# A change to a kernel

A Trainium2 kernel in raw Bass. Each change is traced through the code before it is run; then its result is given, and at the end why.

## The inputs

The reference program's inputs, by name, type and shape:

~~~text
x: float32 [32, 128, 128]
ctx_768: float32 [32, 77, 96]
g_xattn: float32 [1]
g_ffn: float32 [1]
L0_xattn_norm_g: float32 [128]
L0_xattn_norm_b: float32 [128]
L0_xattn_tnorm_g: float32 [96]
L0_xattn_tnorm_b: float32 [96]
L0_xattn_Wq: float32 [128, 128]
L0_xattn_bq: float32 [128]
L0_xattn_Wk: float32 [96, 128]
L0_xattn_bk: float32 [128]
L0_xattn_Wv: float32 [96, 128]
L0_xattn_bv: float32 [128]
L0_ffn_w_router: float32 [128, 8]
L0_ffn_w1: float32 [8, 128, 128]
L0_ffn_w2: float32 [8, 128, 128]
~~~

## The kernel

This version passes the check below. Parts that the changes do not touch are left out, as marked.

~~~python
from contextlib import ExitStack
import concourse.bass as bass
from concourse import mybir
ALU = mybir.AluOpType
ACT = mybir.ActivationFunctionType
AX = mybir.AxisListType
F32 = mybir.dt.float32
F32R = mybir.dt.float32r
BF16 = mybir.dt.bfloat16
F16 = mybir.dt.float16
U32 = mybir.dt.uint32
G = 4
PARTS = 3
TERMS = PARTS * PARTS
HEADS_S1 = [(0, 6), (6, 12), (12, 16)]
CH = 4
SLOTS = 4
EPS = 1e-5
def landed(s, par, dmas=1):
    return dmas * (8 * (s - par) + 16)
# ... lines 21 to 31 stand in the diff
def ab_order(step, tiles):
# ... lines 33 to 41 stand in the diff
GATE = ["index", "diff", "idx_f", "eq1", "eq2", "den", "p1", "p2", "g1", "g2", "gates"]
def flamingo_kernel(nc, x, ctx, g_xattn, g_ffn, norm_g, norm_b, tnorm_g, tnorm_b,
                    Wq, bq, Wk, bk, Wv, bv, w_router, w1, w2, out):
    B, T, D = x.shape
    N, L = ctx.shape[1:]
    E = w_router.shape[1]
    H = 16
    HD = D // H
    S = B // G
    GT = G * T
    QR = TERMS * HD
    MR = QR + PARTS
    NC = H // CH
    VC = HD * PARTS + 1
    SCALE = float(HD) ** -0.5
    GATE_CUTS = (0, 2, 5, E)
# ... lines 58 to 61 left out
    gates_dram = nc.dram_tensor("gates_scratch", [2, E, G, T], F32, kind="Internal").ap()
    with ExitStack() as stack:
        def sb(name, shape, dt=F32):
            return stack.enter_context(nc.sbuf_tensor(name, shape, dt))
        def sem(name):
            return stack.enter_context(nc.semaphore(name))
# ... lines 68 to 72 left out
        neg_half = sb("neg_half", [128, G])
# ... lines 74 to 88 left out
        NG, NB_, BQ, BK, TG, TB, GX, GF, BQS = range(9)
        def col(i, n=128):
            return vec[0:n, i:i + 1]
        x_sb = sb("x_sb", [T, 2, G, D])
        ctx_sb = sb("ctx_sb", [N, 2, G, L])
        x_res = sb("x_res", [T, 2, G, D])
        x_st = sb("x_st", [T, G, 6])
# ... lines 96 to 102 stand in the diff
        cnT = sb("cnT", [L + 1, G * N])
        q32 = sb("q32", [D, GT])
        k32 = sb("k32", [D, G * N])
# ... lines 106 to 109 left out
        q_parts = sb("q_parts", [D, PARTS, GT], BF16)
        k_parts = sb("k_parts", [D, PARTS, G * N], BF16)
        qs = sb("qs", [MR, 2, H, GT], BF16)
        ks = sb("ks", [MR, 2, H, G * N], BF16)
        vs = sb("vs", [N, 2, G, H, VC], BF16)
# ... lines 115 to 134 left out
        index = sb("index", [T, G, E], U32)
        gt = sb("gt", [T, 8, G])
        gate_s = sb("gate_s", [T, 2, G])
# ... lines 138 to 144 stand in the diff
        hs = sb("hs", [D, 2, GT])
        y_out = sb("y_out", [T, 2, G, D])
# ... lines 147 to 152 left out
        bank_ab = [ps("ab_0"), ps("ab_1")]
# ... lines 154 to 159 left out
        stats_d, norm_d, norm_p = sem("stats_d"), sem("norm_d"), sem("norm_p")
        split_q, split_k, split_v = sem("split_q"), sem("split_k"), sem("split_v")
        q_stacked, k_stacked = sems("q_stacked", 2), sems("k_stacked", 2)
        ones_in = sem("ones_in")
        max_d = sem("max_d")
        m_in = sems("m_in", G)
        s2_ready = sem("s2_ready")
        hi_done, p_done, lo_done = sem("hi_done"), sem("p_done"), sem("lo_done")
        pv_done = sem("pv_done")
        post_d, post_p = sem("post_d"), sem("post_p")
# ... lines 170 to 176 stand in the diff
        held_apart = sem("held_apart")
        block = stack.enter_context(nc.Block())
        def apart(eng):
            eng.sem_inc(held_apart, 1)
# ... lines 181 to 188 left out
        def steps(eng, step, tail):
# ... lines 190 to 193 left out
                step(2 * pair, 0, loop=True)
                step(2 * pair + 1, 1, loop=True)
# ... lines 196 to 216 stand in the diff
        def _(sp):
            def load(s, par, loop=False):
                if loop or s >= 2:
                    sp.wait_ge(norm_d, at(NORM, s - 2, "x_normed"))
                    apart(sp)
                sp.dma_start(ctx_sb[:, par], ctx_v[s]).then_inc(ctx_in[par], 16)
                sp.dma_start(x_sb[:, par], x_v[s]).then_inc(x_in[par], 16)
            def load_rows(s, par, loop=False):
                if loop or s >= 2:
# ... lines 226 to 246 stand in the diff
                sp.dma_start(qs[QR:MR, par, :, T * j:T * j + T], mT[:, j % 2, :]).then_inc(m_in[j], 16)
# ... lines 248 to 258 stand in the diff
                             src.broadcast_to([D, (e1 - e0) * GT])).then_inc(g_in[par][part], 16)
            def store(s, par):
                sp.wait_ge(y_added, s + 1)
                apart(sp)
                sp.dma_start(out_v[s], y_out[:, par]).then_inc(stored[par], 16)
            load(0, 0)
            for dst, src in ((wk_in[:, :], Wk), (wv[0:L, :], Wv), (wv[L:L + 1, :], bv.rearrange("(o n) -> o n", o=1)),
# ... lines 266 to 275 left out
                             (w2_in[:, :, :], w2.rearrange("e d c -> d e c"))):
# ... lines 277 to 300 stand in the diff
                    broadcast_gates(S - 1, 1, part)
                store(S - 2, 0)
                store(S - 1, 1)
                for par in range(2):
                    sp.wait_ge(stored[par], 16 * (S // 2 + 1))
            steps(sp, step, tail)
        @block.tensor
        def _(pe):
# ... lines 309 to 313 left out
            def transposes(s, loop=False):
# ... lines 315 to 320 left out
                p, ready = claim(s, "xT", loop)
# ... lines 322 to 332 stand in the diff
                nc.tensor.matmul(p[:, :], wq[:, :], xnT[:, :], start=True, stop=True).then_inc(ready, 1)
            def project_values(s, loop=False):
                p, ready = claim(s, "v", loop)
                for b in range(G):
                    mm = nc.tensor.matmul(p[0:N, D * b:D * b + D], cnT[:, N * b:N * b + N], wv[:, :],
                                          start=True, stop=True)
                mm.then_inc(ready, 1)
# ... lines 340 to 342 left out
            def scores(s, par, j, c, loop=False):
# ... lines 344 to 351 left out
            def max_turn(s, par, j, loop=False):
                pe.wait_ge(max_d, at(MAXP, G * s + j, "lo"))
                p, ready = claim(s, f"mT{j}", loop)
                apart(pe)
                nc.tensor.transpose(p[:, :].bitcast(BF16)[0:PARTS * H, 0:T],
                                    m_parts[:, :, :].rearrange("t a h -> t (a h)"), ident_bf[:, :]).then_inc(ready, 1)
            def scoresT(s, par, j, c, loop=False):
# ... lines 359 to 368 left out
                mm.then_inc(s2_ready, 1)
            def values(s, par, j, c, loop=False):
# ... lines 371 to 377 stand in the diff
                for h in range(CH * c, CH * c + CH):
                    k = T * (h - CH * c)
                    for part in (p_hi, p_lo):
# ... lines 381 to 383 left out
                mm.then_inc(pv_done, 1)
            def turn(s, par, j, loop=False):
                pe.wait_ge(post_d, at(POST, G * s + j, "normed"))
                p, ready = claim(s, f"turn{j}", loop)
                nc.tensor.transpose(p[:, 0:T], xn2[:, :], ident[:, :]).then_inc(ready, 1)
            def route(s, par, j, loop=False):
                pe.wait_ge(xT_done, G * s + j + 1)
                p, ready = claim(s, f"route{j}", loop)
                nc.tensor.matmul(p[:, 0:E], xT32[:, j % 2, :], wr[:, :], start=True, stop=True).then_inc(ready, 1)
# ... lines 393 to 399 stand in the diff
                    pe.wait_ge(post_d, at(POST, G * s + G - 1, "x_lo"))
                if loop or E * s + e >= 2:
                    pe.wait_ge(u_done, E * s + e - 1)
# ... lines 403 to 406 left out
            def output(s, par, e, loop=False):
                pe.wait_ge(hs_done, E * s + e + 1)
                if e == 0 and (loop or s > 0):
                    pe.wait_ge(y_added, s)
                for b in range(G):
                    mm = nc.tensor.matmul(bank_y[:, D * b:D * b + D], hs[:, e % 2, T * b:T * b + T], w2s[:, e, :],
                                          start=(e == 0 and b == 0), stop=(e == E - 1), skip_group_check=True)
                mm.then_inc(y_done, 1)
# ... lines 415 to 483 stand in the diff
                    if e:
                        output(S - 1, 1, e - 1)
                output(S - 1, 1, E - 1)
            steps(pe, step, tail)
        @block.scalar
        def _(act):
            def evacuate_xT(s):
                bank, n = ab(s, "xT")
                act.wait_ge(ab_ready[bank], n)
                nc.scalar.activation(xnT[:, :], bank_ab[bank][:, :], ACT.Identity, bias=col(NB_),
                                     scale=col(NG)).then_inc(ab_taken[bank], 1)
            def evacuate_k(s, par, loop=False):
# ... lines 496 to 501 left out
                nc.scalar.activation(k32[:, :], bank_ab[bank][:, 0:G * N], ACT.Identity,
                                     bias=col(BK)).then_inc(ab_taken[bank], 1)
            def evacuate_q(s, par, loop=False):
                bank, n = ab(s, "q")
                act.wait_ge(ab_ready[bank], n)
                if loop or s > 0:
                    act.wait_ge(q_stacked[1 - par], landed(s - 1, 1 - par, TERMS))
                nc.scalar.activation(q_parts[:, 0, :], bank_ab[bank][:, :], ACT.Identity,
# ... lines 510 to 520 stand in the diff
                bank, n = ab(s, f"turn{j}")
                act.wait_ge(ab_ready[bank], n)
                nc.scalar.activation(xT32[:, j % 2, :], bank_ab[bank][:, 0:T], ACT.Copy).then_inc(xT_done, 1)
                nc.scalar.activation(x_hi[:, par, T * j:T * j + T], bank_ab[bank][:, 0:T],
                                     ACT.Copy).then_inc(ab_taken[bank], 1)
            def exponent(s, j, c, loop=False):
# ... lines 527 to 533 left out
            def square(s, e, loop=False):
                n = E * s + e
                act.wait_ge(u_done, n + 1)
                if loop or n >= 2:
                    act.wait_ge(y_done, n - 1)
                nc.scalar.activation(hs[:, e % 2, :], u[:, e % 2, :], ACT.Square).then_inc(hs_done, 1)
            def gate_exp(s):
                act.wait_ge(gate_d, at(GATE, s, "diff"))
                nc.scalar.activation(gt[:, 1, :], gt[:, 0, :], ACT.Exp).then_inc(gate_e, 1)
            act.wait_ge(w_in, 16 * 15)
            nc.scalar.activation(vec[:, GX:GX + 2], vec[:, GX:GX + 2], ACT.Tanh).then_inc(tanh_done, 1)
# ... lines 545 to 578 stand in the diff
                gate_exp(S - 1)
                for e in range(E):
                    square(S - 1, e)
            steps(act, step, tail)
        @block.vector
        def _(dve):
            def stats(s, par, loop=False):
# ... lines 586 to 599 left out
                ins.then_inc(stats_d, 1)
                for b in range(G):
                    ins = nc.vector.bn_aggr(x_mv[:, b, :], x_st[:, b, :])
                ins.then_inc(stats_d, 1)
                yield
            def normalise(s, par, loop=False):
# ... lines 606 to 619 stand in the diff
                        yield
            def evacuate_ctxT(s):
                bank, n = ab(s, "ctxT")
                dve.wait_ge(ab_ready[bank], n)
                nc.vector.tensor_scalar(cnT[0:L, :], bank_ab[bank][0:L, 0:G * N], col(TG, L), col(TB, L),
                                        ALU.mult, ALU.add).then_inc(ab_taken[bank], 1)
# ... lines 626 to 635 stand in the diff
                bank, n = ab(s, "k")
                dve.wait_ge(ab_taken[bank], n)
                yield from split(s, "k", split_k, k32[:, :], k_rest[:, :], [k_parts[:, a, :] for a in range(PARTS)])
            def split_queries(s, par, loop=False):
                bank, n = ab(s, "q")
                dve.wait_ge(ab_taken[bank], n)
                yield from split(s, "q", split_q, q32[:, :], q_rest[:, :], [q_parts[:, a, :] for a in range(PARTS)])
            def split_values(s, par, loop=False):
# ... lines 644 to 664 stand in the diff
                    bank, k = ab(s, f"s1{'abc'[c]}{j}")
# ... lines 666 to 685 left out
            def max_store(s, par, j, loop=False):
# ... lines 687 to 694 left out
            def attended(s, par, j, loop=False):
                n = G * s + j
                dve.wait_ge(pv_done, NC * n + NC)
                view = bank_c[:, 0:VC * H].rearrange("t (h v) -> t h v", v=VC)
# ... lines 699 to 724 left out
            def normalise2(s, par, j):
                n = G * s + j
                dve.wait_ge(post_p, at(POST_P, n, "rstd"))
                nc.vector.tensor_scalar(xn2[:, :], x1[:, par, j, :], mv2[:, 0:1], rs2[:, 1:2], ALU.subtract,
                                        ALU.mult).then_inc(post_d, 1)
            def low_x(s, par, j):
                bank, k = ab(s, f"turn{j}")
                dve.wait_ge(ab_taken[bank], k)
                nc.vector.tensor_tensor(x_lo[:, par, T * j:T * j + T], xT32[:, j % 2, :],
                                        x_hi[:, par, T * j:T * j + T].bitcast(F32), ALU.subtract).then_inc(post_d, 1)
# ... lines 735 to 741 left out
            def gate(s):
# ... lines 743 to 767 left out
                nc.vector.tensor_tensor(gt[:, 4, :], gt[:, 1, :], gt[:, 3, :], ALU.mult).then_inc(gate_d, 1)
                yield
            def gate_columns(s):
                dve.wait_ge(gate_p, s + 1)
                for which, dst in ((0, eq1), (1, eq2)):
                    sq = gate_s[:, which, :].rearrange("t (b o) -> t b o", o=1)
                    nc.vector.tensor_tensor(dst[:, :, :], dst[:, :, :], sq.broadcast_to([T, G, E]),
# ... lines 775 to 781 stand in the diff
                dve.wait_ge(ab_ready[bank], k)
                nc.vector.tensor_copy(gatesT[:, :], bank_ab[bank][0:G * E, 0:T]).then_inc(ab_taken[bank], 1)
            def gated(s, par, e, loop=False):
                n = E * s + e
                if e in GATE_CUTS:
                    dve.wait_ge(g_in[par][GATE_CUTS.index(e)], landed(s, par))
# ... lines 788 to 792 left out
            def finish(s, par, loop=False):
                dve.wait_ge(y_done, E * s + E)
                dve.wait_ge(stored[par], landed(s, par))
                nc.vector.tensor_tensor(y_out[:, par].rearrange("t b d -> t (b d)"),
                                        x1[:, par].rearrange("t b d -> t (b d)"), bank_y[:, :],
                                        ALU.add).then_inc(y_added, 1)
            def chained(*stages):
                for stage in stages:
                    yield from stage
            def take(stage, count=1):
                for _ in range(count):
                    next(stage, None)
# ... lines 805 to 818 left out
            nc.vector.tensor_tensor(w1_lo[:, :, :], w1_in[:, :, :], w1_hi[:, :, :].bitcast(F32),
                                    ALU.subtract).then_inc(w_made, 1)
            dve.wait_ge(tanh_done, 1)
# ... lines 822 to 906 stand in the diff
                finish(S - 2, 0)
                for e in range(E):
                    gated(S - 1, 1, e)
                finish(S - 1, 1)
# ... lines 911 to 937 stand in the diff
                pool.wait_ge(hi_done, m + 1)
                pool.wait_ge(p_done, m + 1)
                nc.gpsimd.tensor_tensor(p_lo[:, c, :], p32[:, c, :], p_hi[:, c, :],
                                        ALU.subtract).then_inc(lo_done, 1)
            def rstd(n):
# ... lines 943 to 957 left out
            nc.gpsimd.memset(neg_half[:, :], -0.5).then_inc(const_made, 1)
            for e in range(E):
                nc.gpsimd.memset(iota[:, :, e], float(e)).then_inc(const_made, 1)
# ... lines 961 to 981 stand in the diff
            steps(pool, step, tail)
# ... lines 983 to 1000 left out
~~~

## The check

Each version is built for the chip and then run in the instruction-level simulator with its race detector on. The run must end, and the outputs must be finite and agree with the reference within bounds. A version can fail by a data race, a semaphore race, a deadlock, NaN or inf, wrong values, a read of memory that it has not written, or a refusal by the build. The simulator fills memory that was never written with NaN and refuses most reads of bytes that still belong to an earlier tile.

## Change 1, to the kernel above

~~~diff
--- before.py
+++ after.py
@@ -21,11 +21,11 @@
 def at(steps, n, name):
     return len(steps) * n + steps.index(name) + 1
 AB_USES = [
-    (0, "s1a1"), (0, "s1b1"), (0, "s1c1"), (0, "mT1"), (-1, "turn3"), (-1, "route3"), (1, "ctxT"), (1, "xT"),
-    (0, "s1a2"), (-1, "gates"), (0, "s1b2"), (0, "s1c2"), (1, "k"), (1, "q"), (0, "mT2"), (1, "v"), (0, "turn0"),
-    (0, "route0"),
-    (0, "s1a3"), (0, "s1b3"), (0, "s1c3"), (0, "mT3"), (0, "turn1"), (0, "route1"),
-    (1, "s1a0"), (1, "s1b0"), (1, "s1c0"), (1, "mT0"), (0, "turn2"), (0, "route2"),
+    (0, "s1b1"), (0, "s1c1"), (-1, "route2"), (0, "mT1"), (-1, "turn3"), (1, "ctxT"), (1, "xT"), (0, "s1a2"),
+    (0, "s1b2"), (0, "s1c2"), (-1, "route3"), (1, "k"), (1, "q"), (0, "mT2"), (1, "v"), (0, "turn0"),
+    (-1, "gates"), (0, "s1a3"),
+    (0, "s1b3"), (0, "s1c3"), (0, "route0"), (0, "mT3"), (0, "turn1"), (1, "s1a0"),
+    (1, "s1b0"), (1, "s1c0"), (0, "route1"), (1, "mT0"), (0, "turn2"), (1, "s1a1"),
 ]
 AB_SHIFT = {name: -shift for shift, name in AB_USES}
 AB_HALF = len(AB_USES) // 2
@@ -33,9 +33,8 @@
     return [name for shift, name in AB_USES if 0 <= step + shift < tiles]
 STATS = ["ctx_stats", "x_stats", "ctx_moments", "x_moments"]
 NORM = ["ctx_normed", "x_normed"]
-NORM_P = ["var_eps", "rstd1", "v_r", "v_rr", "v2_eps", "rstd2", "rstd", "cvar_eps", "crstd"]
-SPLIT_QK = ["rest", "mid", "lo"]
-SPLIT_V = ["hi", "rest", "mid", "lo"]
+NORM_P = ["cvar_eps", "crstd", "var_eps", "rstd"]
+SPLIT = ["rest", "mid", "lo"]
 MAXP = ["hi", "rest", "mid", "lo"]
 POST = ["summed", "recip", "scaled", "x1", "stats", "moments", "normed", "x_lo", "top"]
 POST_P = ["var_eps", "rstd"]
@@ -96,7 +95,7 @@
         c_st = sb("c_st", [N, G, 6])
         x_mv = sb("x_mv", [T, G, 2])
         c_mv = sb("c_mv", [N, G, 2])
-        nrm = sb("nrm", [T, 8, G])
+        nrm = sb("nrm", [T, 4, G])
         xn = sb("xn", [T, G, D])
         cn = sb("cn", [N, G, L])
         xnT = sb("xnT", [D, GT])
@@ -138,7 +137,7 @@
         idx_f = sb("idx_f", [T, G, 2])
         eq1 = sb("eq1", [T, G, E])
         eq2 = sb("eq2", [T, G, E])
-        gates = sb("gates", [T, G, E])
+        gates = sb("gates", [T, E, G])
         gatesT = sb("gatesT", [G * E, T])
         gb = sb("gb", [D, 2, E, GT])
         u = sb("u", [D, 2, GT])
@@ -170,7 +169,7 @@
         gate_d, gate_e, gate_p = sem("gate_d"), sem("gate_e"), sem("gate_p")
         g_stored = sems("g_stored", 2)
         g_in = [sems(f"g_in{par}_", len(GATE_CUTS) - 1) for par in range(2)]
-        xT_done, hi_k, hi_q = sem("xT_done"), sem("hi_k"), sem("hi_q")
+        xT_done, hi_k, hi_q, hi_v = sem("xT_done"), sem("hi_k"), sem("hi_q"), sem("hi_v")
         h_ready, u_done, hs_done, y_done = sem("h_ready"), sem("u_done"), sem("hs_done"), sem("y_done")
         y_added = sem("y_added")
         stored = sems("stored", 2)
@@ -196,21 +195,21 @@
             step(S - 2, 0)
             step(S - 1, 1)
             tail()
-        def previous(i, j):
-            return (i, j - 1) if j else (i - 1, G - 1)
         def ffn_units(i, j):
-            return ((i - 2, 0, (6, 7)), (i - 1, 1, ()), (i - 1, 1, (0, 1, 2)), (i - 1, 1, (3, 4, 5)))[j]
+            return ((i - 2, 0, 4, (5, 6, 7)), (i - 2, 0, 7, (None, None, None)),
+                    (i - 1, 1, None, (None, 0, 1)), (i - 1, 1, 1, (2, 3, 4)))[j]
         def slots(i, par, loop=False):
+            def batch(t, b):
+                t, d, b = t + b // G, (b // G) % 2, b % G
+                return (t, par ^ d, b) if exists(t, loop) else None
             for j in range(SLOTS):
-                sf, d, experts = ffn_units(i, j)
-                experts = experts if exists(sf, loop) else ()
-                now = (i, par, j) if exists(i, loop) else None
-                sp_, pj = previous(i, j)
-                post = (sp_, par if j else 1 - par, pj) if exists(sp_, loop) and now else None
-                sm, mj = (i, j + 1) if j + 1 < G else (i + 1, 0)
-                top_ = (sm, par if j + 1 < G else 1 - par, mj) if exists(sm, loop) and (now or not mj) else None
+                now = batch(i, j)
+                after = [batch(i, j - 1), batch(i, j - 2)] if now else [None, None]
+                ahead = [batch(i, j + 1), batch(i, j + 2)]
                 nxt = (i + 1, 1 - par) if exists(i + 1, loop) else None
-                yield j, now, post, top_, nxt, sf, par ^ d, experts
+                sf, d, pending, experts = ffn_units(i, j)
+                ffn = (sf, par ^ d, pending, experts) if exists(sf, loop) else (sf, par ^ d, None, (None,) * 3)
+                yield j, now, after, ahead, nxt, ffn
         def exists(t, loop=False):
             return loop or 0 <= t < S
         @block.sync
@@ -226,21 +225,25 @@
                     sp.wait_ge(post_d, at(POST, G * (s - 2) + G - 1, "x1"))
                     apart(sp)
                 sp.dma_start(x_res[:, par], x_v[s]).then_inc(res_in[par], 16)
-            def stack_k(s, par, loop=False):
-                sp.wait_ge(split_k, at(SPLIT_QK, s, "lo"))
-                apart(sp)
-                if loop or s >= 2:
-                    sp.wait_ge(s2_ready, H // CH * G * (s - 1))
+            def stack_k(s, par, b, loop=False):
+                if b == 0:
+                    if loop or s >= 2:
+                        sp.wait_ge(s2_ready, NC * G * (s - 1))
+                        apart(sp)
+                    sp.wait_ge(hi_k, s + 1)
+                else:
+                    sp.wait_ge(split_k, at(SPLIT, s, SPLIT[b]))
                 for a in range(PARTS):
-                    for b in range(PARTS):
-                        r = HD * (PARTS * a + b)
-                        sp.dma_start(ks[r:r + HD, par], k_parts[:, b, :]).then_inc(k_stacked[par], 16)
-            def stack_q(s, par, loop=False):
-                sp.wait_ge(split_q, at(SPLIT_QK, s, "lo"))
-                for a in range(PARTS):
-                    for b in range(PARTS):
-                        r = HD * (PARTS * a + b)
-                        sp.dma_start(qs[r:r + HD, par], q_parts[:, a, :]).then_inc(q_stacked[par], 16)
+                    r = HD * (PARTS * a + b)
+                    sp.dma_start(ks[r:r + HD, par], k_parts[:, b, :]).then_inc(k_stacked[par], 16)
+            def stack_q(s, par, a, loop=False):
+                if a == 0:
+                    sp.wait_ge(hi_q, s + 1)
+                else:
+                    sp.wait_ge(split_q, at(SPLIT, s, SPLIT[a]))
+                for b in range(PARTS):
+                    r = HD * (PARTS * a + b)
+                    sp.dma_start(qs[r:r + HD, par], q_parts[:, a, :]).then_inc(q_stacked[par], 16)
             def max_rows(s, par, j):
                 bank, n = ab(s, f"mT{j}")
                 sp.wait_ge(ab_taken[bank], n)
@@ -248,11 +251,10 @@
             def spread_gates(s, par):
                 bank, n = ab(s, "gates")
                 sp.wait_ge(ab_taken[bank], n)
-                for b in range(G):
-                    sp.dma_start(gates_dram[par, :, b, :], gatesT[E * b:E * b + E, :]).then_inc(g_stored[par], 16)
+                sp.dma_start(gates_dram[par].rearrange("e b t -> (e b) t"), gatesT[:, :]).then_inc(g_stored[par], 16)
             def broadcast_gates(s, par, part):
                 if part == 0:
-                    sp.wait_ge(g_stored[par], landed(s, par, G))
+                    sp.wait_ge(g_stored[par], landed(s, par))
                 e0, e1 = GATE_CUTS[part], GATE_CUTS[part + 1]
                 src = gates_dram[par, e0:e1].rearrange("e b t -> (e b t)").rearrange("(o n) -> o n", o=1)
                 sp.dma_start(gb[:, par, e0:e1].rearrange("p e n -> p (e n)"),
@@ -277,24 +279,31 @@
                 with nc.allow_non_contiguous_dma(reason="short vectors"):
                     sp.dma_start(dst, src).then_inc(w_in, 16)
             def step(i, par, loop=False):
-                for j, now, post, top_, nxt, sf, pf, experts in slots(i, par, loop):
+                for j, now, after, ahead, nxt, ffn in slots(i, par, loop):
                     if j == 0 and nxt:
                         if loop or i + 2 < S:
                             load(i + 2, par, loop)
                         load_rows(i + 1, 1 - par, loop)
-                    if j == 1 and (loop or i >= 1):
-                        spread_gates(i - 1, 1 - par)
-                        for part in range(len(GATE_CUTS) - 1):
-                            broadcast_gates(i - 1, 1 - par, part)
-                    if top_:
-                        max_rows(top_[0], top_[1], top_[2])
                     if j == 1 and nxt:
                         if not loop and i == -1:
                             sp.wait_ge(w_made, ONES)
-                        stack_k(i + 1, 1 - par, loop)
-                        stack_q(i + 1, 1 - par, loop)
+                        stack_k(i + 1, 1 - par, 0, loop)
                     if j == 1 and (loop or i >= 2):
                         store(i - 2, par)
+                    if ahead[0]:
+                        max_rows(*ahead[0])
+                    if j == 1 and nxt:
+                        stack_k(i + 1, 1 - par, 1, loop)
+                        stack_k(i + 1, 1 - par, 2, loop)
+                        stack_q(i + 1, 1 - par, 0, loop)
+                        stack_q(i + 1, 1 - par, 1, loop)
+                    if j == 1 and (loop or i >= 1):
+                        spread_gates(i - 1, 1 - par)
+                    if j == 1 and nxt:
+                        stack_q(i + 1, 1 - par, 2, loop)
+                    if j == 1 and (loop or i >= 1):
+                        for part in range(len(GATE_CUTS) - 1):
+                            broadcast_gates(i - 1, 1 - par, part)
             def tail():
                 spread_gates(S - 1, 1)
                 for part in range(len(GATE_CUTS) - 1):
@@ -322,11 +331,12 @@
                 for b in range(G):
                     mm = nc.tensor.transpose(p[:, T * b:T * b + T], xn[:, b, :], ident[:, :])
                 mm.then_inc(ready, 1)
-            def project(s, par, loop=False):
+            def project_keys(s, loop=False):
                 bank, n = ab(s, "ctxT")
                 pe.wait_ge(ab_taken[bank], n)
                 p, ready = claim(s, "k", loop)
                 nc.tensor.matmul(p[:, 0:G * N], wk[:, :], cnT[0:L, :], start=True, stop=True).then_inc(ready, 1)
+            def project_queries(s, loop=False):
                 bank, n = ab(s, "xT")
                 pe.wait_ge(ab_taken[bank], n)
                 p, ready = claim(s, "q", loop)
@@ -371,7 +381,7 @@
                 n = G * s + j
                 m = NC * n + c
                 if c == 0:
-                    pe.wait_ge(split_v, at(SPLIT_V, s, "lo"))
+                    pe.wait_ge(split_v, at(SPLIT, s, "lo"))
                     if loop or n > 0:
                         pe.wait_ge(post_d, at(POST, n - 1, "recip"))
                 pe.wait_ge(lo_done, m + 1)
@@ -393,7 +403,7 @@
             def gates_turn(s, loop=False):
                 pe.wait_ge(gate_d, at(GATE, s, "gates"))
                 p, ready = claim(s, "gates", loop)
-                nc.tensor.transpose(p[0:G * E, 0:T], gates[:, :, :].rearrange("t b e -> t (b e)"),
+                nc.tensor.transpose(p[0:G * E, 0:T], gates[:, :, :].rearrange("t e b -> t (e b)"),
                                     ident[:, :]).then_inc(ready, 1)
             def hidden(s, par, e, loop=False):
                 if e == 0:
@@ -415,69 +425,67 @@
             pe.wait_ge(const_made, CONSTS)
             pe.wait_ge(w_made, WEIGHTS)
             def step(i, par, loop=False):
-                for j, now, post, top_, nxt, sf, pf, experts in slots(i, par, loop):
-                    e = list(experts) + [None] * 3
-                    if post:
-                        values(*post, 2, loop)
+                for j, now, after, ahead, nxt, ffn in slots(i, par, loop):
+                    sf, pf, pending, e = ffn
                     if now:
                         scoresT(*now, 0, loop)
-                    if top_:
-                        scores(*top_, 0, loop)
-                    if post:
-                        values(*post, 3, loop)
+                    if ahead[0]:
+                        scores(*ahead[0], 1, loop)
+                    if pending is not None:
+                        output(sf, pf, pending, loop)
+                    if ahead[0]:
+                        scores(*ahead[0], 2, loop)
+                    if after[0]:
+                        values(*after[0], 3, loop)
+                    if after[1]:
+                        route(*after[1], loop)
+                    if e[0] is not None:
+                        hidden(sf, pf, e[0], loop)
+                    if j == 1 and nxt:
+                        project_keys(nxt[0], loop)
+                    if now:
+                        scoresT(*now, 1, loop)
+                        values(*now, 0, loop)
+                    if e[1] is not None:
+                        hidden(sf, pf, e[1], loop)
+                    if j == 1 and nxt:
+                        project_queries(nxt[0], loop)
+                    if ahead[0]:
+                        max_turn(*ahead[0], loop)
+                    if e[0] is not None:
+                        output(sf, pf, e[0], loop)
+                    if now:
+                        scoresT(*now, 2, loop)
+                        values(*now, 1, loop)
+                    if e[2] is not None:
+                        hidden(sf, pf, e[2], loop)
+                    if j == 1 and nxt:
+                        project_values(nxt[0], loop)
+                    if after[0]:
+                        turn(*after[0], loop)
+                    if now:
+                        scoresT(*now, 3, loop)
+                    if e[1] is not None:
+                        output(sf, pf, e[1], loop)
                     if j == 1 and (loop or i >= 1):
                         gates_turn(i - 1, loop)
-                    if top_:
-                        scores(*top_, 1, loop)
-                    if j == 3 and e[0]:
-                        output(sf, pf, e[0] - 1, loop)
-                    if j == 0 and e[0]:
-                        output(sf, pf, e[0] - 1, loop)
-                    if now:
-                        scoresT(*now, 1, loop)
-                    if e[0] is not None:
-                        hidden(sf, pf, e[0], loop)
-                    if top_:
-                        scores(*top_, 2, loop)
-                    if now:
-                        scoresT(*now, 2, loop)
-                    if e[1]:
-                        hidden(sf, pf, e[1], loop)
-                    if j == 1 and nxt:
-                        project(*nxt, loop)
-                    if now:
-                        scoresT(*now, 3, loop)
-                    if e[1]:
-                        output(sf, pf, e[0], loop)
-                    if top_:
-                        max_turn(*top_, loop)
-                    if j == 1 and nxt:
-                        project_values(nxt[0], loop)
-                    if now:
-                        values(*now, 0, loop)
-                    if post:
-                        turn(*post, loop)
-                    if e[2]:
-                        hidden(sf, pf, e[2], loop)
-                    if e[1]:
-                        output(sf, pf, e[1], loop)
-                    if post:
-                        route(*post, loop)
-                    if now:
-                        values(*now, 1, loop)
+                    if now:
+                        values(*now, 2, loop)
                     if j == 0 and nxt:
                         transposes(nxt[0], loop)
+                    if ahead[1]:
+                        scores(*ahead[1], 0, loop)
             def tail():
-                last = (S - 1, 1, G - 1)
-                values(*last, 2)
-                values(*last, 3)
-                output(S - 2, 0, 5)
-                hidden(S - 2, 0, 6)
-                hidden(S - 2, 0, 7)
-                output(S - 2, 0, 6)
-                turn(*last)
-                route(*last)
-                output(S - 2, 0, 7)
+                output(S - 2, 0, 4)
+                values(S - 1, 1, G - 1, 3)
+                route(S - 1, 1, G - 2)
+                for e in range(5, E):
+                    hidden(S - 2, 0, e)
+                    if e > 5:
+                        output(S - 2, 0, e - 1)
+                turn(S - 1, 1, G - 1)
+                route(S - 1, 1, G - 1)
+                output(S - 2, 0, E - 1)
                 gates_turn(S - 1)
                 for e in range(E):
                     hidden(S - 1, 1, e)
@@ -510,11 +518,16 @@
                                      bias=col(BQS)).then_inc(hi_q, 1)
                 nc.scalar.activation(q32[:, :], bank_ab[bank][:, :], ACT.Identity,
                                      bias=col(BQS)).then_inc(ab_taken[bank], 1)
-            def evacuate_v(s, loop=False):
+            def evacuate_v(s, par, loop=False):
                 bank, n = ab(s, "v")
+                if loop or s >= 2:
+                    act.wait_ge(pv_done, NC * G * (s - 1))
                 act.wait_ge(ab_ready[bank], n)
+                nc.scalar.activation(vs[:, par, :, :, 0:HD * PARTS].rearrange("n b h (d a) -> n a (b h) d", a=PARTS)[:, 0],
+                                     bank_ab[bank][0:N, :].rearrange("n (c d) -> n c d", d=HD), ACT.Copy,
+                                     scale=col(GX, N)).then_inc(hi_v, 1)
                 if loop or s > 0:
-                    act.wait_ge(split_v, at(SPLIT_V, s - 1, "rest"))
+                    act.wait_ge(split_v, at(SPLIT, s - 1, "rest"))
                 nc.scalar.activation(v32[:, :, :].rearrange("n b d -> n (b d)"), bank_ab[bank][0:N, :], ACT.Copy,
                                      scale=col(GX, N)).then_inc(ab_taken[bank], 1)
             def evacuate_turned(s, par, j, loop=False):
@@ -545,34 +558,36 @@
             act.wait_ge(tanh_done, 1)
             act.wait_ge(w_made, ONES + 1)
             def step(i, par, loop=False):
-                for j, now, post, top_, nxt, sf, pf, experts in slots(i, par, loop):
-                    e = list(experts) + [None] * 3
+                for j, now, after, ahead, nxt, ffn in slots(i, par, loop):
+                    sf, pf, pending, e = ffn
                     if j == 1 and nxt:
                         evacuate_xT(nxt[0])
                     if now:
                         exponent(i, j, 0, loop)
+                    if j == 1 and nxt:
+                        evacuate_k(*nxt, loop)
+                    if now:
                         exponent(i, j, 1, loop)
                     if e[0] is not None:
                         square(sf, e[0], loop)
-                    if j == 1 and nxt:
-                        evacuate_k(*nxt, loop)
-                    if now:
-                        exponent(i, j, 2, loop)
+                    if j == 1 and (loop or i >= 1):
+                        gate_exp(i - 1)
                     if j == 1 and nxt:
                         evacuate_q(*nxt, loop)
-                    if post:
-                        evacuate_turned(*post, loop)
-                    if e[1]:
+                    if now:
+                        exponent(i, j, 2, loop)
+                    if e[1] is not None:
                         square(sf, e[1], loop)
+                    if j == 1 and nxt:
+                        evacuate_v(*nxt, loop)
                     if now:
                         exponent(i, j, 3, loop)
-                    if j == 1 and nxt:
-                        evacuate_v(nxt[0], loop)
-                    if e[2]:
+                    if e[2] is not None:
                         square(sf, e[2], loop)
-                    if j == 0 and (loop or i > 0):
-                        gate_exp(i - 1)
+                    if after[0]:
+                        evacuate_turned(*after[0], loop)
             def tail():
+                square(S - 2, 5)
                 square(S - 2, 6)
                 evacuate_turned(S - 1, 1, G - 1)
                 square(S - 2, 7)
@@ -606,14 +621,14 @@
                 dve.wait_ge(norm_p, at(NORM_P, s, "crstd"))
                 for b in range(G):
                     ins = nc.vector.tensor_scalar(cn[:, b, :], ctx_sb[:, par, b, :], c_mv[:, b, 0:1],
-                                                  nrm[0:N, 7, b:b + 1], ALU.subtract, ALU.mult)
+                                                  nrm[0:N, 1, b:b + 1], ALU.subtract, ALU.mult)
                     if b == G - 1:
                         ins.then_inc(norm_d, 1)
                     if b % 2:
                         yield
                 for b in range(G):
                     ins = nc.vector.tensor_scalar(xn[:, b, :], x_sb[:, par, b, :], x_mv[:, b, 0:1],
-                                                  nrm[:, 5, b:b + 1], ALU.subtract, ALU.mult)
+                                                  nrm[:, 3, b:b + 1], ALU.subtract, ALU.mult)
                     if b == G - 1:
                         ins.then_inc(norm_d, 1)
                     if b % 2:
@@ -626,10 +641,10 @@
             def split(s, name, done, src, rest, parts):
                 nc.vector.tensor_tensor(rest, src, parts[0], ALU.subtract).then_inc(done, 1)
                 yield
-                dve.wait_ge(done, at(SPLIT_QK, s, "rest"))
+                dve.wait_ge(done, at(SPLIT, s, "rest"))
                 nc.vector.tensor_copy(parts[1], rest).then_inc(done, 1)
                 yield
-                dve.wait_ge(done, at(SPLIT_QK, s, "mid"))
+                dve.wait_ge(done, at(SPLIT, s, "mid"))
                 nc.vector.tensor_tensor(parts[2], rest, parts[1], ALU.subtract).then_inc(done, 1)
                 yield
             def split_keys(s, par, loop=False):
@@ -644,21 +659,9 @@
                 view = vs[:, par, :, :, 0:HD * PARTS].rearrange("n b h (d a) -> n a (b h) d", a=PARTS)
                 v = v32[:, :, :].rearrange("n b (h d) -> n (b h) d", d=HD)
                 rest = v_rest[:, :, :].rearrange("n b (h d) -> n (b h) d", d=HD)
-                if loop or s >= 2:
-                    dve.wait_ge(pv_done, NC * G * (s - 1))
                 bank, n = ab(s, "v")
                 dve.wait_ge(ab_taken[bank], n)
-                nc.vector.tensor_copy(view[:, 0], v).then_inc(split_v, 1)
-                yield
-                dve.wait_ge(split_v, at(SPLIT_V, s, "hi"))
-                nc.vector.tensor_tensor(rest, v, view[:, 0], ALU.subtract).then_inc(split_v, 1)
-                yield
-                dve.wait_ge(split_v, at(SPLIT_V, s, "rest"))
-                nc.vector.tensor_copy(view[:, 1], rest).then_inc(split_v, 1)
-                yield
-                dve.wait_ge(split_v, at(SPLIT_V, s, "mid"))
-                nc.vector.tensor_tensor(view[:, 2], rest, view[:, 1], ALU.subtract).then_inc(split_v, 1)
-                yield
+                yield from split(s, "v", split_v, v, rest, [view[:, a] for a in range(PARTS)])
             def maximum(s, par, j, loop=False):
                 n = G * s + j
                 for c, (h0, h1) in enumerate(HEADS_S1):
@@ -775,7 +778,7 @@
                                             ALU.mult).then_inc(gate_d, 1)
                 yield
                 dve.wait_ge(gate_d, at(GATE, s, "g2"))
-                nc.vector.tensor_tensor(gates[:, :, :], eq1[:, :, :], eq2[:, :, :], ALU.add).then_inc(gate_d, 1)
+                nc.vector.tensor_tensor(gates[:, :, :].rearrange("t e b -> t b e"), eq1[:, :, :], eq2[:, :, :], ALU.add).then_inc(gate_d, 1)
                 yield
             def gate_rows(s):
                 bank, k = ab(s, "gates")
@@ -822,85 +825,81 @@
             nc.vector.tensor_scalar(w2s[:, :, :], w2_in[:, :, :], col(GF), None, ALU.mult).then_inc(w_made, 1)
             dve.wait_ge(w_made, WEIGHTS)
             def step(i, par, loop=False):
-                for j, now, post, top_, nxt, sf, pf, experts in slots(i, par, loop):
-                    e = list(experts) + [None] * 3
+                for j, now, after, ahead, nxt, ffn in slots(i, par, loop):
+                    sf, pf, pending, e = ffn
                     none = iter(())
-                    m = maximum(*top_, loop) if top_ else none
-                    p = attended(*post, loop) if post else none
-                    norm = split_ = gate_ = none
-                    if not loop and i == -1:
-                        if j == 0:
-                            first = stats(0, 0)
-                            take(first, 3)
-                            take(normalise(0, 0), 4)
-                            evacuate_ctxT(0)
-                    elif nxt and j == 0:
-                        norm = normalise(*nxt, loop)
+                    top_scores = maximum(*ahead[0], loop) if ahead[0] else none
+                    post = attended(*after[0], loop) if after[0] else none
+                    gates_now = j == 1 and (loop or i >= 1)
+                    gating = gate(i - 1) if gates_now else none
+                    prepare = none
+                    if nxt and j == 0:
+                        if not loop and i == -1:
+                            take(stats(0, 0), 3)
+                        prepare = normalise(*nxt, loop)
                     if nxt and j == 1:
-                        split_ = chained(split_keys(*nxt, loop), split_queries(*nxt, loop))
+                        prepare = chained(split_keys(*nxt, loop), split_queries(*nxt, loop))
                     if nxt and j == 2:
-                        split_ = split_values(*nxt, loop)
+                        prepare = split_values(*nxt, loop)
                     if j == 3 and (loop or i + 2 < S):
-                        norm = stats(i + 2, par, loop)
-                    if j == 0 and post:
-                        gate_ = gate(i - 1)
-                    take(m)
-                    if j == 1 and (loop or i >= 1):
-                        g = gate_columns(i - 1)
-                        take(g)
-                    take(p)
-                    if j == 1 and (loop or i >= 1):
-                        take(g)
-                    take(p)
-                    if j == 1 and (loop or i >= 1):
-                        gate_rows(i - 1)
-                    take(m)
-                    if j == 1 and exists(i - 2, loop):
-                        finish(i - 2, par, loop)
-                    take(p)
-                    take(m)
-                    take(p)
-                    take(norm)
-                    take(m)
-                    take(p)
+                        prepare = stats(i + 2, par, loop)
+                    take(top_scores, 2)
+                    if after[1]:
+                        low_x(*after[1])
+                    take(top_scores)
+                    if after[1]:
+                        routed(*after[1])
+                    take(gating)
+                    take(post)
+                    take(gating)
+                    take(top_scores)
                     if e[0] is not None:
                         gated(sf, pf, e[0], loop)
-                    take(m)
-                    take(norm)
-                    take(split_)
-                    take(m)
-                    if post:
-                        normalise2(*post)
-                    take(split_)
-                    take(m)
-                    if e[1]:
+                    if j == 1 and (loop or i >= 2):
+                        finish(sf, pf, loop)
+                    take(top_scores)
+                    take(post)
+                    take(gating)
+                    take(top_scores)
+                    take(post)
+                    take(gating)
+                    take(top_scores)
+                    take(post)
+                    take(prepare)
+                    take(post)
+                    take(gating)
+                    if ahead[0]:
+                        max_store(*ahead[0], loop)
+                    take(gating)
+                    if e[1] is not None:
                         gated(sf, pf, e[1], loop)
-                    take(split_)
-                    take(norm)
-                    if top_:
-                        max_store(*top_, loop)
-                    take(norm)
-                    if post:
-                        low_x(*post)
-                    take(split_)
-                    if e[2]:
+                    take(prepare)
+                    if after[0]:
+                        normalise2(*after[0])
+                    if e[2] is not None:
                         gated(sf, pf, e[2], loop)
-                    take(split_)
-                    if post:
-                        routed(*post)
-                    take(split_)
-                    take(gate_, 3)
-                    if j == 0 and nxt and not (not loop and i == -1):
+                    take(prepare, 3)
+                    if gates_now:
+                        columns = gate_columns(i - 1)
+                        take(columns)
+                        take(prepare)
+                        take(columns)
+                        gate_rows(i - 1)
+                    take(prepare)
+                    if nxt and j == 0:
                         evacuate_ctxT(nxt[0])
-                    take(gate_, 3)
             def tail():
-                last = (S - 1, 1, G - 1)
-                take(attended(*last), 5)
+                low_x(S - 1, 1, G - 2)
+                routed(S - 1, 1, G - 2)
+                post = attended(S - 1, 1, G - 1)
+                take(post)
+                gated(S - 2, 0, 5)
+                take(post, 4)
                 gated(S - 2, 0, 6)
-                normalise2(*last)
+                normalise2(S - 1, 1, G - 1)
                 gated(S - 2, 0, 7)
-                low_x(*last)
-                routed(*last)
+                low_x(S - 1, 1, G - 1)
+                routed(S - 1, 1, G - 1)
                 take(gate(S - 1), 6)
                 take(gate_columns(S - 1), 2)
                 gate_rows(S - 1)
@@ -911,27 +910,14 @@
             steps(dve, step, tail)
         @block.gpsimd
         def _(pool):
-            def norm_rstd(s):
-                pool.wait_ge(stats_d, at(STATS, s, "x_moments"))
+            def norm_rstd(s, which):
+                pool.wait_ge(stats_d, at(STATS, s, f"{which}_moments"))
                 apart(pool)
-                var, cvar = x_mv[:, :, 1], c_mv[:, :, 1]
-                nc.gpsimd.tensor_scalar(nrm[:, 0, :], var, EPS, None, ALU.add).then_inc(norm_p, 1)
-                pool.wait_ge(norm_p, at(NORM_P, s, "var_eps"))
-                nc.gpsimd.tensor_tensor(nrm[:, 1, :], nrm[:, 0, :], neg_half[:, :], ALU.pow).then_inc(norm_p, 1)
-                pool.wait_ge(norm_p, at(NORM_P, s, "rstd1"))
-                nc.gpsimd.tensor_tensor(nrm[:, 2, :], var, nrm[:, 1, :], ALU.mult).then_inc(norm_p, 1)
-                pool.wait_ge(norm_p, at(NORM_P, s, "v_r"))
-                nc.gpsimd.tensor_tensor(nrm[:, 3, :], nrm[:, 2, :], nrm[:, 1, :], ALU.mult).then_inc(norm_p, 1)
-                pool.wait_ge(norm_p, at(NORM_P, s, "v_rr"))
-                apart(pool)
-                nc.gpsimd.tensor_scalar(nrm[:, 4, :], nrm[:, 3, :], EPS, None, ALU.add).then_inc(norm_p, 1)
-                pool.wait_ge(norm_p, at(NORM_P, s, "v2_eps"))
-                nc.gpsimd.tensor_tensor(nrm[:, 0, :], nrm[:, 4, :], neg_half[:, :], ALU.pow).then_inc(norm_p, 1)
-                pool.wait_ge(norm_p, at(NORM_P, s, "rstd2"))
-                nc.gpsimd.tensor_tensor(nrm[:, 5, :], nrm[:, 0, :], nrm[:, 1, :], ALU.mult).then_inc(norm_p, 1)
-                nc.gpsimd.tensor_scalar(nrm[0:N, 6, :], cvar, EPS, None, ALU.add).then_inc(norm_p, 1)
-                pool.wait_ge(norm_p, at(NORM_P, s, "cvar_eps"))
-                nc.gpsimd.tensor_tensor(nrm[0:N, 7, :], nrm[0:N, 6, :], neg_half[0:N, :],
+                n, mv, k, scale, eps, names = {"ctx": (N, c_mv, 0, 1.0, EPS, ("cvar_eps", "crstd")),
+                                               "x": (T, x_mv, 2, 1.0 + EPS, EPS * EPS, ("var_eps", "rstd"))}[which]
+                nc.gpsimd.tensor_scalar(nrm[0:n, k, :], mv[:, :, 1], scale, eps, ALU.mult, ALU.add).then_inc(norm_p, 1)
+                pool.wait_ge(norm_p, at(NORM_P, s, names[0]))
+                nc.gpsimd.tensor_tensor(nrm[0:n, k + 1, :], nrm[0:n, k, :], neg_half[0:n, :],
                                         ALU.pow).then_inc(norm_p, 1)
             def low_part(s, j, c):
                 m = NC * (G * s + j) + c
@@ -961,21 +947,23 @@
             for par in range(2):
                 nc.gpsimd.memset(y_out[:, par, :, :], 0.0).then_inc(stored[par], 16)
             def step(i, par, loop=False):
-                for j, now, post, top_, nxt, sf, pf, experts in slots(i, par, loop):
-                    if not loop and i == -1 and j == 0:
-                        norm_rstd(0)
+                for j, now, after, ahead, nxt, ffn in slots(i, par, loop):
+                    if j == 0 and nxt:
+                        norm_rstd(i + 1, "ctx")
+                    if now:
+                        low_part(i, j, 0)
+                    if j == 0 and nxt:
+                        norm_rstd(i + 1, "x")
+                    if now:
+                        low_part(i, j, 1)
+                    if after[0]:
+                        rstd(G * after[0][0] + after[0][2])
+                    if now:
+                        low_part(i, j, 2)
                     if j == 1 and (loop or i >= 1):
                         gate_roots(i - 1)
                     if now:
-                        low_part(i, j, 0)
-                        low_part(i, j, 1)
-                    if post:
-                        rstd(G * post[0] + post[2])
-                    if now:
-                        low_part(i, j, 2)
                         low_part(i, j, 3)
-                    if j == 3 and (loop or i + 2 < S):
-                        norm_rstd(i + 2)
             def tail():
                 rstd(G * (S - 1) + G - 1)
                 gate_roots(S - 1)
~~~

### Trace

1. The hunks, in order.
 - AB_USES is reordered; both lists have 30 entries. It governs banks ab_0/ab_1 and ab_ready/ab_taken.
 - NORM_P goes from nine names to four, in a new order; SPLIT_QK and SPLIT_V become SPLIT.
 - nrm shrinks to [T, 4, G]; gates becomes [T, E, G]; hi_v is added.
 - ffn_units and slots get new tuples (after, ahead, ffn).
 - SP: stack_k and stack_q go part by part; spread_gates is one DMA; the step order changes.
 - PE: project is split in two; gates_turn uses "e b" order; step and tail are rewritten.
 - ACT: evacuate_v writes the high part of vs itself; step and tail are rewritten.
 - DVE: normalise reads nrm rows 1 and 3; split_values uses split; the gates view, step and tail change.
 - Pool: norm_rstd(s, which) uses two ops each for ctx and x, and the step is rewritten.

2. Does the PE claim order match AB_USES? In a steady step, slot 0 issues s1b1, s1c1, route2 (-1), mT1, turn3 (-1), ctxT, xT, s1a2. Slot 1 issues s1b2, s1c2, route3, k, q, mT2, v, turn0, gates, s1a3. Slot 2 issues s1b3, s1c3, route0, mT3, turn1, s1a0. Slot 3 issues s1b0, s1c0, route1, mT0, turn2, s1a1. That is the list exactly. Step -1 issues ctxT, xT, k, q, v, s1a0, s1b0, s1c0, mT0, s1a1, which are the ten shift-1 names. The tail issues route2, turn3, route3, gates, the four shift -1 names. The body of `ab` is left out, so bank numbers cannot be recomputed; the order agrees.

3. Does post_d still count in POST order? "x_lo" and "top" of batch n-1 now come one slot later. In DVE's step `low_x(*after[1])` and `routed(*after[1])` stand before the first `take(post)`, so x_lo and top of n-1 (values 9n-1 and 9n) precede "summed" of n (9n+1). attended gets five takes, as in the old step, and the tail gives 1+4. This closes.

4. Is xT32[:, j % 2] overwritten early? evacuate_turned(n) waits for turn(n). PE issues route(n-1) before turn(n), and matmuls complete in program order. turn(n) also waits for "normed" of n, which DVE issues after low_x(n-1). Both older readers are covered.

5. SP stacking. stack_k(b=0) waits `hi_k, s + 1`, then parts 1 and 2 wait "mid" and "lo" of SPLIT. Each call issues three DMAs, hence nine in all, matching `landed(s - 1, 1 - par, TERMS)`. At s=2 the s2_ready bound is NC*G*1=16, all score transposes of step 0. stack_q follows on the same queue behind that wait. This closes.

6. Gates. gates "t (e b)" puts row e*G+b in gatesT, and `gates_dram[par].rearrange("e b t -> (e b) t")` has the same order. One DMA gives 16, and `landed(s, par)` for s=0, par=0 is 16. gatesT is rewritten only after DVE's gated calls have waited on g_in for the earlier tile. This closes.

7. split_values waits ab_taken of "v", raised by the later ACT instruction; the Trainium skill's PSUM material describes ScalarE as a strict FIFO. PE waits for "lo" before reading. Nothing reads hi_v, which does no harm.

8. Slot 1 cycle check. DVE takes three maxima before routed, which frees the banks needed by route3 and k. No cycle shows in the printed order. FFN outputs run 0; 1,2,3; 4,5,6; 7, in order, and finish(i-2) follows pending output 7 in slot 1.

9. Normalisation arithmetic. The old product (v+eps)^-0.5 times (v/(v+eps)+eps)^-0.5 equals (v(1+eps)+eps²)^-0.5, and the new x branch computes `scale, eps` = 1+EPS, EPS*EPS. Correct. Rows 0..3 fit nrm [T, 4, G].

10. Normalisation order. Pool writes ctx first: cvar_eps (4s+1), crstd (4s+2); then x: var_eps (4s+3), rstd (4s+4). The DVE side has one wait: `dve.wait_ge(norm_p, at(NORM_P, s, "crstd"))`. It is followed by the ctx loop reading `nrm[0:N, 1, b:b + 1]`, then directly by the x loop reading `nrm[:, 3, b:b + 1]`. The hunk is contiguous from the first line of normalise to its last yield, and holds no wait for "rstd". In the old list crstd was the ninth and last name, so the one wait covered row 5 too; now it stops two increments short of row 3. Question: does something else order Pool's row-3 write before the x loop?

11. Steady step: DVE calls normalise2(after[0]) before `take(prepare, 3)`, and that waits post_p "rstd", which Pool issues behind norm_rstd(i+1, "x"). This may order those trips, indirectly, though the Trainium skill warns that Pool instructions are no barrier between its cores.

12. Step -1, slot 0: now, after and ahead are all None, so post is none, `if after[0]` skips normalise2, and maximum, gated and max_store do not run. DVE does stats(0, 0), then normalise: wait norm_p >= 2, four ctx instructions, then four x instructions. Pool's steps are: wait ctx_moments, two ops (norm_p 1, 2); wait x_moments; var_eps into row 2 (3); wait 3; pow into row 3 (4). DVE's x reads and Pool's pow are ordered by nothing: value 2 can be reached before var_eps is even issued. Step 0, slot 0 has after[0] = batch(0, -1), which is None, so normalise(1) waits only for 6 while rstd is 8. Same hole.

13. What would the simulator see? DVE runs four ctx instructions first, so Pool's two tiny ops may well land in time and leave finite values; the missing order stands on any schedule. The detector should report Pool's write of nrm[:, 3] against DVE's scalar-operand read. If Pool were late, unwritten memory would be read instead, which is possible but not certain.

14. Weighing: banks, stacking, gates and post counts close. The one fault is certain and is met in the prologue, while the first tile is normalised. The forecast is a data race on nrm row 3 between Pool and DVE.

Verdict before the run: it fails with a data race (chance of passing: 4 in 100).

### Result

The version failed with a data race.

~~~text
RaceCondition: Single-core race (core 0)
READ(x_mv) without proper synchronization with prior op WRITE(x_mv) which is DVE instruction #23, but this READ is only synchronized with DVE instructions through #22.
Prior Instruction I-4549 : DVE BNStatsAggregate out=[dt.float32@x_mv_set:[[8, 128], [1, 2]]] in=[dt.float32@x_st_set:[[24, 128], [1, 6]]] 
Current Instruction I-4558 : DVE TensorScalarPtr out=[dt.float32@xn_set:[[512, 128], [1, 128]]] in=[dt.float32@x_sb_set:[[1024, 128], [1, 128]], dt.float32@x_mv_set:[[8, 128], [1, 1]], dt.float32@nrm_set+12:[[16, 128], [1, 1]]] op0=AluOpType.subtract reverse0=False op1=AluOpType.mult reverse1=False apply_transpose=False is_tensor_scalar_addr=False is_scalar_tensor_tensor=False is_tensor_tensor_scan=False negate_second_output=False 
~~~

## Trying a fix

Steps 10 and 12 found the missing "rstd" wait. `nrm_set+12` is row 3, column 0. The message names its other victim: "crstd" reaches back only to `ctx_moments` (#22), not the last x `bn_aggr` (#23). Waiting for "rstd" orders both operands, because Pool waits for `x_moments`.

~~~diff
--- before.py
+++ after.py
@@ -627,4 +627,5 @@
                     if b % 2:
                         yield
+                dve.wait_ge(norm_p, at(NORM_P, s, "rstd"))
                 for b in range(G):
                     ins = nc.vector.tensor_scalar(xn[:, b, :], x_sb[:, par, b, :], x_mv[:, b, 0:1],
~~~

The x loop now starts after norm_p reaches 4s+4, so `x_mv` and row 3 are complete. A later `bn_aggr` also stays behind Pool's `x_mv` read. The new risk is a cycle through `low_part(i, 0, 0)`, but its score transposes and exponent precede this point, and `normalise2` already waits behind the same Pool work in steady steps. A second fault hidden in the large reordering remains the main doubt. Chance of passing: 80 in 100.

The patched version passed the check.

The run confirms that the added wait closes the reported race and that no further fault shows in the simulator; the patched version was not run on a chip. The wait cures the fault: it supplies the missing order for both operands and leaves the rest of the change as it was. The cause's "the last x `bn_aggr` (#23)" is false: the printed `x_mv_set` access has no offset, so it is batch 0's, the first. The forecast's claim about the exponent rests partly on left-out lines.

## Why change 1 failed

The rule behind the message is that a DVE read needs proper synchronization, a wait or an explicit drain, even after its own engine's write. Before the change `crstd` was the last name in `NORM_P`, and Pool issued everything behind a wait for `x_moments`, so one wait protected the x loop's operands.

A chip is exposed too. Nothing orders Pool's cross-engine row 3 write before that read in the prologue. For `x_mv` alone the Trainium skill's VectorE page is milder: it measured stale same-engine reads between consecutive operations, and one intervening operation removed them; here three more `bn_aggr` and four ctx instructions intervene.

The trace in hindsight. The verdict, a data race, was right. Step 10 decided it, by finding that the single wait "stops two increments short of row 3"; step 12 ran it in the prologue.

Step 13 is false in "The detector should report Pool's write of nrm[:, 3]": the message names `x_mv`, written by DVE's own BNStatsAggregate. Step 14 repeats this in "a data race on nrm row 3 between Pool and DVE"; the reported pair is DVE with DVE. No step noticed that the `x_mv` read lost its order with the same wait. The row 3 hole is real but was not reported, and the patched version closes it with the same wait.

Step 2 leaned on the left-out `ab`, and step 8 on the left-out bodies of `maximum` and `gate`. The patched version, which differs only by the wait, settles those doubts and the ones on stacking, gates and values for the simulator.

To carry over. When a producer's steps are reordered or split and a consumer keeps one old wait, check that the named step still comes after every step whose result the consumer needs, and list everything the old wait ordered transitively, including the consumer engine's own earlier writes.
